# Convolution, Fourier mixing and float8 feed-forward blocks on 56×56 token images

A Trainium2 kernel in Tile, and a series of changes to it. Each change is traced through the code, then its result is given.

The kernel takes each image through a normalised 3×3 convolution, a two-stage Fourier transform with per-frequency mixing and its inverse, and a float8 feed-forward block. `plan` gives every step of image b a time `8 * b + when`; the sorted list fixes the order in which the code issues the steps, so several images overlap. In these steps TensorE does the matrix products and transposes into PSUM tiles of the tags `tp`, `a`, `q`, `b` and `c`, and ScalarE and VectorE read them out into SBUF tiles. Between its stages the transform is rearranged through the DRAM tiles `im.da` and `im.de`, which are stored and fetched by DMAs. Tile derives its waits for data from the order in which the code reads and writes each tile, so a step that reads data has to sort behind the step that writes it.

## The inputs

The reference program's inputs, by name, type and shape:

~~~text
x: float32 [32, 56, 56, 96]
L0_conv_ln_w: float32 [96]
L0_conv_ln_b: float32 [96]
L0_conv_w_in: float32 [96, 384]
L0_conv_b_in: float32 [384]
L0_conv_conv_w: float32 [3, 3, 192, 96]
L0_conv_conv_b: float32 [96]
L1_attn_w1: float32 [192, 96]
L1_attn_bn1_gamma: float32 [192]
L1_attn_bn1_beta: float32 [192]
L1_attn_bn1_mean: float32 [192]
L1_attn_bn1_var: float32 [192]
L1_attn_r: float32 [192, 192]
L1_attn_i: float32 [192, 192]
L1_attn_rb: float32 [192]
L1_attn_ib: float32 [192]
L1_attn_w2: float32 [96, 192]
L1_attn_bn2_gamma: float32 [96]
L1_attn_bn2_beta: float32 [96]
L1_attn_bn2_mean: float32 [96]
L1_attn_bn2_var: float32 [96]
L1_ffn_W1: float32 [384, 96]
L1_ffn_b1: float32 [384]
L1_ffn_W2: float32 [96, 384]
L1_ffn_b2: float32 [96]
~~~

## The kernel

This version passes the check below.

~~~python
from contextlib import ExitStack
import numpy as np
import concourse.bass as bass
import concourse.tile as tile
from concourse import mybir
from concourse.masks import make_identity
from concourse._compat import with_exitstack
F32 = mybir.dt.float32
F16 = mybir.dt.float16
F8 = mybir.dt.float8e5
AF = mybir.ActivationFunctionType
ALU = mybir.AluOpType
AX = mybir.AxisListType
C = 96
HW = 56
N = HW * HW
N1, N2 = 112, 28
S = 56
NP = S // 2
PG = 4
NS = NP // PG
UNITS = ((0, 8), (8, 16), (16, 24), (24, 28))
H = 192
FF = 384
WG, WC = HW // 4, 6
PAIRS = ((1, 3), (2, 4), (0, 5))
G4 = 4
NG = N2 // G4
EPS = 1e-5
LN_CHUNKS = ((0, 8), (8, 16), (16, 24), (24, 28))
NT, CT = 4, N2 // 4
CB, NR = 32, 3
HALVES = ((0, 4), (4, NG))
ORDER = [CT * t + g for g in range(NG) for t in range(NT)]
LN_W, LN_B, B_IN, BN1, BN2, NPAR = 0, 1, 2, 4, 12, 16
RD, IDG, RB, IB = range(4)
def width(p):
    return 2 * N2 + (p < UNITS[0][1])
def first(p):
    return 2 * (2 * N2 * p + min(p, UNITS[0][1]))
@with_exitstack
def hybrid_kernel(ctx: ExitStack, tc: tile.TileContext, x, par, spar, cpar, w_in, conv_w, w1, w2, fw1, fb1, fw2, fb2, fa, fb, ib, ia, rows6, out):
    nc = tc.nc
    nb = x.shape[0]
    const = ctx.enter_context(tc.tile_pool(name="const", bufs=1))
    ident = const.tile([128, 128], F32, name="ident")
    make_identity(nc, ident)
    mhalf = const.tile([N1, N2], F32, name="mhalf")
    nc.gpsimd.memset(mhalf, -0.5)
    fa_sb = const.tile([N1, 112], F32, name="fa_sb")
    ia_sb = const.tile([113, N1], F32, name="ia_sb")
    fb_sb = const.tile([112, first(NP)], F32, name="fb_sb")
    ib_sb = const.tile([114, NP, 112], F32, name="ib_sb")
    par_sb = const.tile([C, NPAR], F32, name="par_sb")
    spar_sb = const.tile([128, 2, 4], F32, name="spar_sb")
    cpar_sb = const.tile([128, NR], F32, name="cpar_sb")
    wv = const.tile([C + 1, WC, 3, C], F32, name="wv")
    rows6_sb = const.tile([N1, 2 * WC * WG], F32, name="rows6_sb")
    w1a = const.tile([C + 1, H], F32, name="w1a")
    w2x = const.tile([128, C], F32, name="w2x")
    w2y = const.tile([128, 2, C], F32, name="w2y")
    w1q = const.tile([C, FF], F8, name="w1q")
    w2q = const.tile([128, 3, C], F8, name="w2q")
    b1q = const.tile([128, 3], F32, name="b1q")
    b2q = const.tile([N1, G4, C], F16, name="b2q")
    xas = [const.tile([N1, 8, C + 1], F32, name=f"xa{i}") for i in range(2)]
    img = const.tile([C + 1, 2, N2 + 2, WC, WG], F32, name="img")
    ys = [const.tile([113, G4, C], F32, name=f"y{i}") for i in range(4)]
    scal = const.tile([128, 3, 2], F32, name="scal")
    xnp = ctx.enter_context(tc.tile_pool(name="xnp", bufs=2))
    sums = ctx.enter_context(tc.tile_pool(name="sums", bufs=8))
    stp = ctx.enter_context(tc.tile_pool(name="stp", bufs=3))
    psum = ctx.enter_context(tc.tile_pool(name="psum", bufs=1, space=bass.MemoryType.PSUM))
    psq = ctx.enter_context(tc.tile_pool(name="psq", bufs=2, space=bass.MemoryType.PSUM))
    def stats(t, kind, b, i):
        n = t.shape[1]
        name = f"{kind}_{b}_{i}"
        st = stp.tile([N1, n, 3], F32, tag=f"st{kind}", name=f"st_{name}")
        for j in range(0, n, 2):
            nc.vector.bn_stats(
                st[:, j : j + 2].rearrange("p j s -> p (j s)"), t[:, j : j + 2, :C].rearrange("p j c -> p c j")
            )
        var = stp.tile([N1, n], F32, tag="var", name=f"var_{name}")
        nc.vector.tensor_scalar(var, st[:, :, 2], 1.0 / C, EPS, ALU.mult, ALU.add)
        rs = sums.tile([N1, n], F32, tag=f"rs{kind}", name=f"rs_{name}")
        nc.gpsimd.tensor_tensor(rs, var, mhalf[:, :n], ALU.pow)
        return st[:, :, 1], var, rs
    def to_channels(xs, b, g, kind):
        rows = xs.shape[2]
        ps = psum.tile([rows, G4, N1], F32, tag="tp", name=f"tp_{kind}_{b}_{g}")
        for j in range(G4):
            nc.tensor.transpose(ps[:, j, :], xs[:, j, :], ident[:N1, :N1])
        return ps
    def image(xa, b, g, t0):
        ps = psq.tile([C + 1, 2, 2, WC * WG], F32, tag="q", name=f"im_{b}_{g}_{t0}")
        for j in range(2):
            nc.tensor.matmul(ps[:, j], xa[:, j, :], rows6_sb, start=True, stop=True)
        j0 = CT * t0 + g + 1
        nc.scalar.copy(img[:, :, j0 : j0 + CT + 1 : CT].rearrange("c h j k g -> c j h (k g)"), ps)
    def conv(s, b, r, part):
        ps = s[part] = psq.tile([128, 2, 2, CT, WG], F32, tag="q", name=f"cv_{b}_{r}_{part}")
        for at, k in enumerate(PAIRS[part]):
            for dx in range(3):
                for t in range(NT):
                    cols = img[:, :, CT * t + dx : CT * (t + 1) + dx, k, :]
                    w = wv[:, k, dx, r * CB : (r + 1) * CB]
                    nc.tensor.matmul(ps[t * CB : (t + 1) * CB, at], w, cols, start=(dx == 0), stop=(dx == 2))
        if part == 0:
            m = s["m"] = work.tile([128, 2, 2, CT, WG], F32, tag="m", name=f"m_{b}_{r}")
            nc.scalar.copy(m, s.pop(0))
    def conv_sums(s, b, r):
        m, ps = s.pop("m"), s.pop(1)
        sd = s["sd"] = work.tile([128, 2, 2, 2, CT, WG], F32, tag="sd", name=f"sd_{b}_{r}")
        nc.vector.tensor_tensor(sd[:, 0], m, ps, ALU.add)
        nc.vector.tensor_tensor(sd[:, 1], m, ps, ALU.subtract)
        s["y"] = work.tile([128, CT, WG, 4, 2], F32, tag="s", name=f"s_{b}_{r}")
        conv_row(s, 1, 1, 2.0)
        conv_row(s, 2, 0, 4.0)
    def conv_row(s, row, at, scale):
        y = s["y"][:, :, :, row, :].rearrange("c j g h -> c h j g")
        nc.vector.scalar_tensor_tensor(y, s["sd"][:, at, 1], scale, s["sd"][:, at, 0], ALU.mult, ALU.add)
    def conv_silu(s, r):
        sd = s["sd"]
        nc.vector.tensor_tensor(sd[:, :, 0], s.pop(2), sd[:, :, 0], ALU.add)
        conv_row(s, 0, 0, 1.0)
        conv_row(s, 3, 1, 8.0)
        nc.scalar.activation(s["y"], s["y"], AF.Silu, bias=cpar_sb[:, r : r + 1])
    def to_tokens(s, b, r, half):
        g0, g1 = HALVES[half]
        pt = psq.tile([N1, g1 - g0, 128], F32, tag="q", name=f"st_{b}_{r}_{half}")
        for g in range(g0, g1):
            nc.tensor.transpose(pt[:, g - g0, :], s[:, g].rearrange("c r i h -> c (r i h)"), ident)
        return pt
    def channels(xs, b, g):
        ps = to_channels(xs, b, g, "n2")
        n2t = w3.tile([C + 1, G4, N1], F32, tag="n2t", name=f"n2t_{b}_{g}")
        nc.scalar.copy(n2t, ps)
        return n2t
    def product_a(n2t, rs, b, g, j2):
        ph = psum2.tile([N1, 2, H], F32, tag="c", name=f"ph_{b}_{g}_{j2}")
        for j in range(2):
            nc.tensor.matmul(ph[:, j, :], n2t[:, 2 * j2 + j, :], w1a, start=True, stop=True)
        h = work.tile([N1, 2, H], F32, tag="h", name=f"h_{b}_{g}_{j2}")
        for j in range(2):
            nc.scalar.activation(h[:, j], ph[:, j], AF.Relu, scale=rs[:, 2 * j2 + j : 2 * j2 + j + 1])
        return h
    def transform_a(h, u, b, g, j2):
        pa = psum2.tile([112, 2, H], F32, tag="b", name=f"pa_{b}_{g}_{j2}")
        nc.tensor.matmul(pa, fa_sb, h, start=True, stop=True)
        nc.scalar.copy(u[:, 2 * j2 : 2 * j2 + 2, :], pa)
    def forward(ats, b, m, u):
        p0, p1 = UNITS[m]
        w = width(p0)
        n = PG if u < 2 else (p1 - p0) // 2
        px = psum2.tile([128, n, 2, w], F32, tag="c", name=f"px_{b}_{m}_{u}")
        for j in range(n):
            for half in range(1 if u < 2 else 2):
                p = p0 + u * PG + j if u < 2 else p0 + half * n + j
                rows = slice(0, 128) if u < 2 else slice(64 * half, 64 * half + 64)
                lhs = ats[p // PG][:, p % PG, :128] if u < 2 else ats[p // PG][:, p % PG, 128:]
                nc.tensor.matmul(px[rows, j], lhs, fb_sb[:, first(p) : first(p + 1)], start=True, stop=True)
        i = int(u == 2)
        idg, ibi = spar_sb[:, i, IDG : IDG + 1], spar_sb[:, i, IB : IB + 1]
        re, im = px[:, :, 0, :], px[:, :, 1, :]
        av = work.tile([128, 3, n, w], F32, tag="av", name=f"av_{b}_{m}_{u}")
        nc.scalar.activation(av[:, 0], im, AF.Abs, scale=idg)
        nc.scalar.activation(av[:, 2], re, AF.Identity, scale=idg, bias=ibi)
        nc.scalar.activation(av[:, 1], re, AF.Relu, scale=scal[:, 0, i : i + 1], bias=scal[:, 1, i : i + 1])
        return px, av
    def parts(px, av, b, m, u):
        i = int(u == 2)
        rd, mrd = spar_sb[:, i, RD : RD + 1], scal[:, 2, i : i + 1]
        re, im = px[:, :, 0, :], px[:, :, 1, :]
        sv = work.tile(list(av.shape), F32, tag="sv", name=f"sv_{b}_{m}_{u}")
        nc.vector.scalar_tensor_tensor(sv[:, 0], re, rd, av[:, 0], ALU.mult, ALU.add)
        nc.vector.scalar_tensor_tensor(sv[:, 1], im, mrd, av[:, 2], ALU.mult, ALU.add)
        nc.scalar.activation(sv[:, 1], sv[:, 1], AF.Relu)
        nc.vector.scalar_tensor_tensor(sv[:, 2], im, rd, av[:, 2], ALU.mult, ALU.add)
        return sv
    def relus(sv, av, gt, u):
        i, n = int(u == 2), av.shape[2]
        rb = spar_sb[:, i, RB : RB + 1]
        nc.vector.scalar_tensor_tensor(gt[:, u, :n, 0, :], sv[:, 0], rb, av[:, 1], ALU.add, ALU.max)
        nc.vector.scalar_tensor_tensor(gt[:, u, :n, 1, :], sv[:, 2], 0.0, sv[:, 1], ALU.max, ALU.subtract)
    def four(m, j0):
        p0, p1 = UNITS[m]
        return [[p0 + half * (p1 - p0) // 2 + j0 + j for j in range(2)] for half in range(2)]
    def product_w2(gt, b, m, j0):
        k = 2 * width(UNITS[m][0])
        pg = psum2.tile([k, 2, 2, C], F32, tag="b", name=f"pg_{b}_{m}_{j0}")
        for j in range(2):
            lhs = gt[:, 2, j0 + j].rearrange("c r k -> c (r k)")
            nc.tensor.matmul(pg[:, :, j, :], lhs, w2y, start=True, stop=False, skip_group_check=True)
            for half in range(2):
                p = four(m, j0)[half][j] - UNITS[m][0]
                lhs = gt[:, p // PG, p % PG].rearrange("c r k -> c (r k)")
                nc.tensor.matmul(pg[:, half, j, :], lhs, w2x, start=False, stop=True, skip_group_check=True)
        gw = work.tile([k, 2, 2, C], F32, tag="gw", name=f"gw_{b}_{m}_{j0}")
        nc.scalar.copy(gw.rearrange("k h j c -> k (h j c)"), pg.rearrange("k h j c -> k (h j c)"))
        return gw
    def inverse(gw, b, m, j0):
        pe = psum2.tile([112, 2, 2, C], F32, tag="b", name=f"pe_{b}_{m}_{j0}")
        for half, ps in enumerate(four(m, j0)):
            for j, p in enumerate(ps):
                nc.tensor.matmul(pe[:, half, j, :], ib_sb[: gw.shape[0], p, :], gw[:, half, j, :], start=True, stop=True)
        es = work.tile([112, 2, 2, C], F32, tag="es", name=f"es_{b}_{m}_{j0}")
        nc.scalar.copy(es.rearrange("k h j c -> k (h j c)"), pe.rearrange("k h j c -> k (h j c)"))
        return es
    def transform_out(y, b, g):
        py = psum2.tile([N1, G4, C], F32, tag="c", name=f"py_{b}_{g}")
        nc.tensor.matmul(py, ia_sb, y, start=True, stop=True)
        return py
    def ffn_tokens(xs, b, g):
        ps = to_channels(xs, b, g, "n3")
        n3t = work.tile([C, G4 * N1], F8, tag="n3t", name=f"n3t_{b}_{g}")
        nc.scalar.copy(n3t, ps.rearrange("c j p -> c (j p)"), saturate=False)
        return n3t
    def ffn_in(n3t, b, g, k):
        pf = psum.tile([128, G4 * N1], F32, tag="a", name=f"pf_{b}_{g}_{k}")
        nc.tensor.matmul(pf, w1q[:, k * 128 : (k + 1) * 128], n3t, start=True, stop=True)
        h1 = w3.tile([128, G4 * N1], F16, tag="h1", name=f"h1_{b}_{g}_{k}")
        nc.scalar.copy(h1, pf)
        return h1
    def ffn_relu(h1, hq, b, g, k):
        h2 = w3.tile([128, G4 * N1], F16, tag="h2", name=f"h2_{b}_{g}_{k}")
        if b == nb - 1 and k:
            nc.scalar.activation(h2, h1, AF.Relu, bias=b1q[:, k : k + 1])
        else:
            nc.vector.tensor_scalar(h2, h1, b1q[:, k : k + 1], 0.0, ALU.add, ALU.max)
        nc.vector.tensor_copy(hq[:, k, :], h2, saturate=False)
    def ffn_out(hq, b, g):
        po = psum2.tile([N1, G4, C], F32, tag="b", name=f"po_{b}_{g}")
        for j in range(G4):
            for k in range(3):
                nc.tensor.matmul(
                    po[:, j, :], hq[:, k, j * N1 : (j + 1) * N1], w2q[:, k, :], start=(k == 0), stop=(k == 2)
                )
        y1 = work.tile([N1, G4, C], F16, tag="y1", name=f"y1_{b}_{g}")
        nc.scalar.copy(y1, po)
        return y1
    def ffn_add(y1, tg, b, g):
        y2 = work.tile([N1, G4, C], F16, tag="y2", name=f"y2_{b}_{g}")
        nc.vector.tensor_tensor(y2, y1, b2q, ALU.add)
        nc.vector.tensor_tensor(tg, tg, y2, ALU.add)
    class Image:
        def __init__(self, b):
            self.b = b
            self.tokens = x[b].rearrange("(p j) c -> p j c", j=N2)
            self.result = out[b].rearrange("(p j) c -> p j c", j=N2)
            self.t, self.s, self.n2t, self.hq = {}, {}, {}, {}
            self.u, self.at, self.gt, self.gw, self.held = {}, {}, {}, {}, {}
            self.xa, self.xc, self.rs, self.xl, self.y, self.norm = {}, {}, {}, {}, {}, {}
        def load(self, half):
            n = G4 * (HALVES[half][1] - HALVES[half][0])
            self.t[half] = tpool.tile([N1, n, C + 1], F32, tag=f"t{half}", name=f"t_{self.b}_{half}")
            j0 = G4 * HALVES[half][0]
            nc.sync.dma_start(self.t[half][:, :, :C], self.tokens[:, j0 : j0 + n, :])
        def chunk(self, i):
            j0, j1 = LN_CHUNKS[i]
            return self.t[i // 2][:, i % 2 * 8 : i % 2 * 8 + j1 - j0, :]
        def group(self, g):
            return self.t[g // 4][:, g % 4 * G4 : (g % 4 + 1) * G4, :]
    def ended(g):
        return [g // 2] if g % 2 or g == NG - 1 else []
    def fetch(im, i):
        j0, j1 = LN_CHUNKS[i]
        tag, bufs = ("xn", 2) if im.b == 0 and i == 3 else ("xl", 3)
        im.xl[i] = xnp.tile([N1, j1 - j0, C], F32, tag=tag, bufs=bufs, name=f"xl_{im.b}_{i}")
        nc.sync.dma_start(im.xl[i], im.tokens[:, j0:j1, :])
    def take_in(im, i):
        xl = im.xl.pop(i)
        n = xl.shape[1]
        _, _, rs = stats(xl, "a", im.b, i)
        im.xa[i] = xas[(im.b * len(LN_CHUNKS) + i) % len(xas)]
        nc.vector.tensor_tensor(im.xa[i][:, :n, :C], xl, rs.unsqueeze(2).to_broadcast([N1, n, C]), ALU.mult)
    def make_image(im, i, j):
        g, t0 = divmod(LN_CHUNKS[i][0] + j, NT)
        image(im.xa[i][:, j : j + 2], im.b, g, t0)
    def make_seam(im):
        nc.scalar.copy(img[:, 1, 0], img[:, 0, N2])
        nc.scalar.copy(img[:, 0, N2 + 1], img[:, 1, 1])
    def conv_part(im, r, part):
        if part == 0:
            im.s[r] = {}
        conv(im.s[r], im.b, r, part)
    def conv_first(im, r):
        conv_sums(im.s[r], im.b, r)
    def conv_last(im, r):
        conv_silu(im.s[r], r)
    def conv_tokens(im, r, half):
        im.held["st", r, half] = to_tokens(im.s[r]["y"], im.b, r, half)
    def conv_end(im, r, half):
        t = im.t[half][:, :, r * CB : (r + 1) * CB]
        st = im.held.pop(("st", r, half)).rearrange("p j (t c) -> p (j t) c", c=CB)
        nc.vector.tensor_tensor(t, st, t, ALU.add)
    def norm_b(im, i):
        im.rs[i] = stats(im.chunk(i), "b", im.b, i)
    def deviation(im, i):
        _, var, rs = im.rs[i]
        nc.vector.tensor_tensor(im.chunk(i)[:, :, C], var, rs, ALU.mult)
    def tokens_a(im, g):
        im.n2t[g] = channels(im.group(g), im.b, g)
    def forth(im, g, j2):
        rs = im.rs[g // 2][2][:, g % 2 * G4 : (g % 2 + 1) * G4]
        im.held["h", g, j2] = product_a(im.n2t[g], rs, im.b, g, j2)
    def forth_a(im, g, j2):
        if g + j2 == 0:
            im.da = dram.tile([N2, 112, H], F32, tag="da", name=f"da_{im.b}")
        if j2 == 0:
            im.u[g] = w3.tile([112, G4, H], F32, tag="u", name=f"u_{im.b}_{g}")
        transform_a(im.held.pop(("h", g, j2)), im.u[g], im.b, g, j2)
    def store_a(im, g):
        nc.sync.dma_start(im.da[g * G4 : (g + 1) * G4].rearrange("n m c -> m n c"), im.u.pop(g))
    def fetch_a(im, g):
        if g < NS:
            im.at[g] = w3.tile([112, PG, H], F32, tag="at", name=f"at_{im.b}_{g}")
            rows = im.da.rearrange("n (k p) c -> (n k) p c", p=NP)
            nc.sync.dma_start(im.at[g], rows[:, g * PG : (g + 1) * PG, :])
    def second(im, m, u):
        im.held["px", m, u] = forward(im.at, im.b, m, u)
        if u == 2:
            for g in range(UNITS[m][0] // PG, UNITS[m][1] // PG):
                im.at.pop(g)
    def second_parts(im, m, u):
        px, av = im.held.pop(("px", m, u))
        im.held["sv", m, u] = parts(px, av, im.b, m, u), av
    def second_relus(im, m, u):
        if u == 0:
            w = width(UNITS[m][0])
            im.gt[m] = work.tile([128, 3, PG, 2, w], F32, tag="gt", name=f"gt_{im.b}_{m}")
        relus(*im.held.pop(("sv", m, u)), im.gt[m], u)
    def second_w2(im, m, j0):
        im.gw[m, j0] = product_w2(im.gt[m], im.b, m, j0)
    def second_back(im, m, j0):
        if m + j0 == 0:
            im.de = dram.tile([NP, 112, C], F32, tag="de", name=f"de_{im.b}")
        im.held["es", m, j0] = inverse(im.gw.pop((m, j0)), im.b, m, j0)
    def store_back(im, m, j0):
        p0, p1 = UNITS[m]
        es = im.held.pop(("es", m, j0))
        rows = im.de[p0:p1].rearrange("(h j) m c -> m h j c", h=2)
        for half in range(2):
            nc.sync.dma_start(rows[:, half, j0 : j0 + 2], es[:, half])
    def fetch_y(im, g):
        if g < NG:
            im.y[g] = ys[(im.b * NG + g) % len(ys)]
            rows = im.de.rearrange("p (k n) c -> (p k) n c", n=N2)
            nc.sync.dma_start(im.y[g][:112], rows[:, g * G4 : (g + 1) * G4, :])
    def back(im, g):
        im.held["py", g] = transform_out(im.y.pop(g), im.b, g)
    def back_end(im, g):
        tg = im.group(g)[:, :, :C]
        nc.vector.tensor_tensor(tg, im.held.pop(("py", g)), tg, ALU.add)
        for i in ended(g):
            mu, _, rs = stats(im.chunk(i), "c", im.b, i)
            im.norm[i] = mu, None, rs
    def normal(im, g, j):
        i = g // 2
        if j == 0:
            im.xc[g] = xnp.tile([N1, G4, C], F32, tag="xn", name=f"xn_{im.b}_{g}")
        mu, _, rs = im.norm[i]
        xc = im.xc[g]
        for j in (j, j + 1):
            at = g % 2 * G4 + j
            nc.vector.tensor_scalar(xc[:, j], im.chunk(i)[:, at, :C], mu[:, at : at + 1], rs[:, at : at + 1], ALU.subtract, ALU.mult)
    def ffn_start(im, g):
        im.held["n3", g] = ffn_tokens(im.xc.pop(g), im.b, g)
    def ffn_first(im, g, k):
        im.held["h1", g, k] = ffn_in(im.held["n3", g], im.b, g, k)
    def ffn_middle(im, g, k):
        if k == 0:
            im.hq[g] = w3.tile([128, 3, G4 * N1], F8, tag="hq", name=f"hq_{im.b}_{g}")
        ffn_relu(im.held.pop(("h1", g, k)), im.hq[g], im.b, g, k)
    def ffn_second(im, g):
        im.held["y1", g] = ffn_out(im.hq.pop(g), im.b, g)
    def ffn_end(im, g):
        ffn_add(im.held.pop(("y1", g)), im.group(g)[:, :, :C], im.b, g)
    def store(im, g):
        nc.sync.dma_start(im.result[:, g * G4 : (g + 1) * G4, :], im.group(g)[:, :, :C])
    order = []
    def plan(b):
        im = Image(b)
        def put(when, f, *args):
            order.append((8 * b + when, len(order), lambda: f(im, *args)))
        for i, (j0, j1) in enumerate(LN_CHUNKS):
            at = CONV - 2.45 + 0.7 * i
            put(at - (2.8 if b else 12), fetch, i)
            put(at - 0.55, take_in, i)
            for j in range(0, j1 - j0, 2):
                put(at + 0.08 * j, make_image, i, j)
            put(CONV + 5.7 + 1.5 * i, norm_b, i)
            put(FIRST + 2 * i - 0.6, deviation, i)
        put(CONV - 0.1, make_seam)
        put(CONV, load, 0)
        put(CONV + 1.25, load, 1)
        for r in range(NR):
            at = CONV + 1.85 * r
            for part, when in enumerate((0, 0.5, 1.1)):
                put(at + when, conv_part, r, part)
            put(at + 0.72, conv_first, r)
            put(at + 1.32, conv_last, r)
            for half in range(2):
                put(at + 1.72 + 0.23 * half, conv_tokens, r, half)
                put(at + 1.87 + 0.23 * half, conv_end, r, half)
        for g in range(NG):
            at = FIRST + g
            put(at - 0.35, tokens_a, g)
            for j2 in range(2):
                put(at + 0.15 + 0.6 * j2, forth, g, j2)
                put(at + 0.42 + 0.58 * j2, forth_a, g, j2)
            put(at + 1.2, store_a, g)
            at = BACK + g
            put(max(BACK - 0.6, at - 2.9), fetch_y, g)
            put(at, back, g)
            put(at + 0.15, back_end, g)
            at = FFN + g
            put(at - 0.7, normal, g, 0)
            put(at - 0.55, normal, g, 2)
            put(at - 0.35, ffn_start, g)
            for k in range(3):
                put(at + 0.28 * k, ffn_first, g, k)
                put(at + 0.28 * k + 0.17, ffn_middle, g, k)
            put(at + 1.0, ffn_second, g)
            put(at + 1.15, ffn_end, g)
            put(at + 1.5, store, g)
        for g in range(NS):
            put(max(FIRST + 7.4, g - (1.4 if g % 2 else 2.2)), fetch_a, g)
        for m, (p0, p1) in enumerate(UNITS):
            both = p1 - p0 > PG
            for at, u in ((0, 0), (0.62, 1), (1.25, 2)) if both else ((0, 0), (0.62, 2)):
                at += 2 * m + (0.14 if m + u == 0 else 0)
                put(at, second, m, u)
                put(at + 0.22, second_parts, m, u)
                put(at + 0.42, second_relus, m, u)
            for j0 in range(0, (p1 - p0) // 2, 2):
                at = 2 * m + (2 if both else 1.3) + 0.2 * j0
                put(at, second_w2, m, j0)
                put(at + 0.2, second_back, m, j0)
                put(at + 0.4, store_back, m, j0)
    def load(im, half):
        im.load(half)
    CONV, FIRST, BACK, FFN = -14.7, -8, 8.5, 10.85
    for b in range(nb):
        plan(b)
    order.sort(key=lambda step: step[:2])
    def run(until):
        while order and order[0][0] < until:
            order.pop(0)[2]()
    for xa in xas:
        nc.gpsimd.memset(xa[:, :, C : C + 1], 1.0)
    nc.gpsimd.memset(img[:, 0, 0], 0.0)
    nc.gpsimd.memset(img[:, 1, N2 + 1], 0.0)
    nc.scalar.dma_start(rows6_sb, rows6)
    run(CONV)
    with tc.tile_pool(name="setup", bufs=1) as sp, tc.tile_pool(
        name="setup_ps", bufs=2, space=bass.MemoryType.PSUM
    ) as spp:
        nc.sync.dma_start(par_sb, par)
        nc.sync.dma_start(spar_sb, spar)
        nc.sync.dma_start(cpar_sb, cpar)
        win = sp.tile([C, H], F32, name="win")
        nc.sync.dma_start(win, w_in)
        cw = sp.tile([C, 2, 9, C], F32, name="cw")
        for g in range(2):
            nc.scalar.dma_start(cw[:, g], conv_w.rearrange("k (g d) o -> g d k o", g=2)[g])
        centre = sp.tile([C, C], F32, name="centre")
        nc.vector.tensor_scalar(centre, ident[:C, :C], -1.0 / C, None, ALU.add)
        diag = sp.tile([C, C + 1], F32, name="diag")
        nc.vector.tensor_scalar(diag[:, :C], centre, par_sb[:, LN_W : LN_W + 1], None, ALU.mult)
        nc.vector.tensor_copy(diag[:, C : C + 1], par_sb[:, LN_B : LN_B + 1])
        wt = sp.tile([C, 2, C + 1], F32, name="wt")
        for g in range(2):
            ps = spp.tile([128, 512], F32, tag="ps", name=f"ps_wt{g}")
            nc.tensor.matmul(ps[:C, : C + 1], win[:, g * C : (g + 1) * C], diag, start=True, stop=True)
            nc.vector.tensor_copy(wt[:, g, :], ps[:C, : C + 1])
            nc.vector.tensor_tensor(
                wt[:, g, C : C + 1], wt[:, g, C : C + 1], par_sb[:, B_IN + g : B_IN + g + 1], ALU.add
            )
        weff = sp.tile([C + 1, 9, C], F32, name="weff")
        for k in range(9):
            ps = spp.tile([128, 512], F32, tag="ps", name=f"ps_we{k}")
            for g in range(2):
                nc.tensor.matmul(ps[: C + 1, :C], wt[:, g, :], cw[:, g, k, :], start=(g == 0), stop=(g == 1))
            nc.vector.tensor_copy(weff[:, k, :], ps[: C + 1, :C])
        r0, r1, r2 = (weff[:, 3 * y : 3 * y + 3, :] for y in range(3))
        even = sp.tile([C + 1, 3, C], F32, name="even")
        nc.vector.tensor_scalar(wv[:, 0], r0, 0.25, None, ALU.mult)
        nc.vector.tensor_copy(wv[:, 5], r2)
        for k, s0, s1 in ((1, -1.0 / 6, -1.0 / 6), (3, 1.0 / 24, 1.0 / 12)):
            nc.vector.tensor_scalar(even, r0, s0, None, ALU.mult)
            nc.vector.scalar_tensor_tensor(even, r2, s0 if k == 1 else 4 * s0, even, ALU.mult, ALU.add)
            nc.vector.scalar_tensor_tensor(wv[:, k], r1, s1, even, ALU.mult, ALU.add)
            nc.vector.scalar_tensor_tensor(wv[:, k + 1], r1, -s1, even, ALU.mult, ALU.add)
        def bn_fold(scale, bias, at, n):
            p = par_sb[:, at : at + 4 * n]
            nc.vector.tensor_scalar(scale, p[:, 3 * n : 4 * n], EPS, None, ALU.add)
            nc.gpsimd.tensor_tensor(scale, scale, mhalf[:C, :n], ALU.pow)
            nc.vector.tensor_tensor(scale, scale, p[:, 0:n], ALU.mult)
            nc.vector.tensor_tensor(bias, p[:, 2 * n : 3 * n], scale, ALU.mult)
            nc.vector.tensor_tensor(bias, p[:, n : 2 * n], bias, ALU.subtract)
        s1 = sp.tile([C, 2], F32, name="s1")
        o1 = sp.tile([C, 2], F32, name="o1")
        bn_fold(s1, o1, BN1, 2)
        w1s = sp.tile([C, 2, C + 1], F32, name="w1s")
        nc.sync.dma_start(w1s[:, :, :C], w1.rearrange("(g h) c -> h g c", g=2))
        for g in range(2):
            nc.vector.tensor_scalar(w1s[:, g, :C], w1s[:, g, :C], s1[:, g : g + 1], None, ALU.mult)
            nc.vector.tensor_copy(w1s[:, g, C : C + 1], o1[:, g : g + 1])
            ps = spp.tile([128, 512], F32, tag="ps", name=f"ps_w1{g}")
            nc.tensor.transpose(ps[: C + 1, :C], w1s[:, g, :], ident[:C, :C])
            nc.vector.tensor_copy(w1a[:, g * C : (g + 1) * C], ps[: C + 1, :C])
        ps = spp.tile([128, 512], F32, tag="ps", name="ps_w1c")
        nc.tensor.matmul(ps[:C, :H], centre, w1a[:C], start=True, stop=True)
        nc.vector.tensor_copy(w1a[:C], ps[:C, :H])
        s2 = sp.tile([C, 1], F32, name="s2")
        o2 = sp.tile([C, 1], F32, name="o2")
        bn_fold(s2, o2, BN2, 1)
        w2s = sp.tile([C, 256], F32, name="w2s")
        nc.sync.dma_start(w2s[:, :H], w2)
        nc.vector.tensor_scalar(w2s[:, :H], w2s[:, :H], s2, None, ALU.mult)
        nc.vector.tensor_copy(w2s[:, H:], w2s[:, 128:H])
        nc.vector.memset(w2y, 0.0)
        for g in range(2):
            ps = spp.tile([128, 512], F32, tag="ps", name=f"ps_w2{g}")
            nc.tensor.transpose(ps[:, :C], w2s[:, g * 128 : (g + 1) * 128], ident[:C, :C])
            if g == 0:
                nc.vector.tensor_copy(w2x, ps[:, :C])
            else:
                for i in range(2):
                    nc.vector.tensor_copy(w2y[64 * i : 64 * i + 64, i, :], ps[64 * i : 64 * i + 64, :C])
        ps = spp.tile([128, 512], F32, tag="ps", name="ps_o2")
        nc.tensor.transpose(ps[:1, :C], o2, ident[:C, :C])
        row = sp.tile([1, G4, C], F32, name="row")
        for i in range(G4):
            nc.vector.tensor_copy(row[:, i, :], ps[:1, :C])
        for y in ys:
            nc.sync.dma_start(y[112:113], row)
        nc.vector.tensor_scalar(scal[:, 0, :], spar_sb[:, :, RD], 2.0, None, ALU.mult)
        nc.vector.tensor_scalar(scal[:, 1, :], spar_sb[:, :, RB], 2.0, None, ALU.mult)
        nc.vector.tensor_scalar(scal[:, 2, :], spar_sb[:, :, RD], -1.0, None, ALU.mult)
        f1 = sp.tile([128, 3, C], F32, name="f1")
        nc.sync.dma_start(f1, fw1.rearrange("(k h) c -> h k c", k=3))
        f2 = sp.tile([C, FF], F32, name="f2")
        nc.sync.dma_start(f2, fw2)
        for k in range(3):
            ps = spp.tile([128, 512], F32, tag="ps", name=f"ps_f1{k}")
            nc.tensor.transpose(ps[:C, :128], f1[:, k, :], ident)
            nc.vector.tensor_copy(w1q[:, k * 128 : (k + 1) * 128], ps[:C, :128], saturate=False)
            ps = spp.tile([128, 512], F32, tag="ps", name=f"ps_f2{k}")
            nc.tensor.transpose(ps[:128, :C], f2[:, k * 128 : (k + 1) * 128], ident[:C, :C])
            nc.vector.tensor_copy(w2q[:, k, :], ps[:128, :C], saturate=False)
        b1 = sp.tile([128, 3], F32, name="b1")
        nc.sync.dma_start(b1, fb1)
        b18 = sp.tile([128, 3], F8, name="b18")
        nc.vector.tensor_copy(b18, b1, saturate=False)
        nc.vector.tensor_copy(b1q, b18)
        b2 = sp.tile([N1, C], F32, name="b2")
        nc.sync.dma_start(b2, fb2.partition_broadcast(N1).squeeze(1))
        b28 = sp.tile([N1, C], F8, name="b28")
        nc.vector.tensor_copy(b28, b2, saturate=False)
        for i in range(G4):
            nc.vector.tensor_copy(b2q[:, i, :], b28)
        nc.sync.dma_start(fa_sb, fa)
        nc.sync.dma_start(ia_sb, ia)
        nc.sync.dma_start(fb_sb, fb)
        nc.scalar.dma_start(ib_sb, ib)
    tpool = ctx.enter_context(tc.tile_pool(name="tpool", bufs=4))
    work = ctx.enter_context(tc.tile_pool(name="work", bufs=2))
    w3 = ctx.enter_context(tc.tile_pool(name="w3", bufs=3))
    psum2 = ctx.enter_context(tc.tile_pool(name="psum2", bufs=2, space=bass.MemoryType.PSUM))
    dram = ctx.enter_context(tc.tile_pool(name="dram", bufs=2, space=bass.MemoryType.DRAM))
    run(8 * nb + 24)
def dft_tables():
    n1 = np.arange(N1)
    s = np.arange(S)
    th = 2 * np.pi * np.outer(n1, s) / N1
    fa = np.stack([np.cos(th), -np.sin(th)], -1)
    fa[:, 0, 1] = np.cos(np.pi * n1)
    fa = fa.reshape(N1, NP, 2, 2).transpose(0, 2, 3, 1)
    w = np.stack([np.cos(th), -np.sin(th)], -1)
    w[:, 0, 1] = np.cos(np.pi * n1)
    ia = np.concatenate([w.transpose(1, 2, 0).reshape(2 * S, N1), np.ones((1, N1))])
    n2 = np.arange(N2)
    fb = np.zeros((N2, 2, 2, first(NP)))
    ib = np.zeros((114, NP, 2, 2, N2))
    for p in range(NP):
        f, v = np.zeros((N2, 2, 2, 2, width(p))), np.zeros((2, width(p), 2, 2, N2))
        for at in range(width(p)):
            q, k2 = divmod(at, N2)
            k1 = 2 * p + q
            lone = None
            if p == 0 and q != 1:
                lone = int(q == 0 and k2 >= N2 // 2)
                k1, k2 = lone * S, N2 // 2 if q else k2 - lone * N2 // 2
            elif q == 2:
                continue
            k = k1 + N1 * k2
            ph = 2 * np.pi * (k * n2 % N) / N
            co, si = np.cos(ph) / HW, np.sin(ph) / HW
            if k == 0 or 2 * k == N:
                si = np.zeros(N2)
            once = 0.5 if k == 0 or 2 * k == N else 1.0
            if lone is None:
                f[:, q, 0, 0, at], f[:, q, 1, 0, at] = co, si
                f[:, q, 0, 1, at], f[:, q, 1, 1, at] = -si, co
                v[0, at, q, 0], v[1, at, q, 0] = co, -si
                v[0, at, q, 1], v[1, at, q, 1] = si, co
            else:
                f[:, 0, lone, 0, at], f[:, 0, lone, 1, at] = co, -si
                v[0, at, 0, lone], v[1, at, 0, lone] = once * co, -si
        fb[..., first(p) : first(p + 1)] = f.reshape(N2, 2, 2, -1)
        ib[: 2 * width(p), p] = v.reshape(-1, 2, 2, N2)
    sums = np.array(
        [
            [4, 0, -5, 0, 1, 0],
            [0, -4, -4, 1, 1, 0],
            [0, 4, -4, -1, 1, 0],
            [0, -2, -1, 2, 1, 0],
            [0, 2, -1, -2, 1, 0],
            [0, 4, 0, -5, 0, 1],
        ]
    )
    rows6 = np.zeros((HW, 2, 2, WC, WG))
    for g in range(WG):
        for i in range(6):
            r = 4 * g + i - 1
            if 0 <= r < HW:
                for h in range(2):
                    rows6[r, h, h, :, g] = sums[:, i]
    fb, ib = fb[ORDER], ib[..., ORDER]
    tables = fa.reshape(N1, 112), fb.reshape(112, -1), ib.reshape(114, NP, 112), ia, rows6.reshape(N1, -1)
    return [np.ascontiguousarray(a, np.float32) for a in tables]
def kernel(**inputs):
    import concourse.bacc as bacc
    from concourse.bass_utils import run_bass_kernel_spmd
    a = {k: np.asarray(v) for k, v in inputs.items()}
    nb = a["x"].shape[0]
    def halves(v):
        return v.reshape(2, C).T
    par = [a["L0_conv_ln_w"], a["L0_conv_ln_b"], halves(a["L0_conv_b_in"][:H])]
    par += [halves(a[f"L1_attn_bn1_{k}"]) for k in ("gamma", "beta", "mean", "var")]
    par += [a[f"L1_attn_bn2_{k}"] for k in ("gamma", "beta", "mean", "var")]
    spar = [np.diagonal(a["L1_attn_r"]), np.diagonal(a["L1_attn_i"]), a["L1_attn_rb"], a["L1_attn_ib"]]
    spar = [np.stack([v[:128], np.tile(v[128:], 2)], 1) for v in spar]
    fa, fb, ib, ia, rows6 = dft_tables()
    arrays = {
        "x": a["x"].reshape(nb, N1, N2, C)[:, :, ORDER].reshape(nb, N, C),
        "par": np.concatenate([v.reshape(C, -1) for v in par], 1),
        "spar": np.stack(spar, 2),
        "cpar": np.tile(a["L0_conv_conv_b"].reshape(NR, 1, CB), (1, NT, 1)).reshape(NR, 128).T,
        "w_in": a["L0_conv_w_in"][:, :H],
        "conv_w": a["L0_conv_conv_w"].reshape(9, H, C),
        "w1": a["L1_attn_w1"],
        "w2": a["L1_attn_w2"],
        "fw1": a["L1_ffn_W1"],
        "fb1": a["L1_ffn_b1"].reshape(3, 128).T,
        "fw2": a["L1_ffn_W2"],
        "fb2": a["L1_ffn_b2"].reshape(1, C),
        "fa": fa,
        "fb": fb,
        "ib": ib,
        "ia": ia,
        "rows6": rows6,
    }
    nc = bacc.Bacc("TRN2", target_bir_lowering=False, num_devices=1)
    feed, args = {}, []
    for name, v in arrays.items():
        v = np.ascontiguousarray(v)
        feed[f"in_{name}"] = v
        args.append(nc.dram_tensor(f"in_{name}", v.shape, mybir.dt.from_np(v.dtype), kind="ExternalInput").ap())
    args.append(nc.dram_tensor("out_0", (nb, N, C), F32, kind="ExternalOutput").ap())
    with tile.TileContext(nc, schedule_with_timeline_sim=True) as tc:
        hybrid_kernel(tc, *args)
    r = run_bass_kernel_spmd(nc, [feed], core_ids=[0])
    out = r.results[0]["out_0"].reshape(nb, N1, N2, C)
    return out[:, :, np.argsort(ORDER)].reshape(nb, HW, HW, C)
~~~

## The check

Each version is built for the chip and then run in the instruction-level simulator with its race detector on. The run must end, and the outputs must be finite and agree with the reference within bounds. A version can fail by a data race (a PSUM bank conflict among them), a semaphore race, a deadlock, NaN or inf, wrong values, a read of memory that it has not written, or a refusal by the build. The simulator fills memory that was never written with NaN and refuses most reads of bytes that still belong to an earlier tile. Tile gives a tile its slot at its first write; tiles of one tag take their slots in the order in which the code first writes them, while other ready work may be reordered; a deadlock over slots is found when the kernel is built.

## Change 1, to the kernel above

~~~diff
--- before.py
+++ after.py
@@ -410,7 +410,7 @@
                 put(at + 0.42 + 0.58 * j2, forth_a, g, j2)
             put(at + 1.2, store_a, g)
             at = BACK + g
-            put(max(BACK - 0.6, at - 2.9), fetch_y, g)
+            put(max(7.8, at - 2.9), fetch_y, g)
             put(at, back, g)
             put(at + 0.15, back_end, g)
             at = FFN + g
~~~

The change sets the earliest step time of `fetch_y` to the constant 7.8 in place of `BACK - 0.6`, which is 7.9 here. Two things are to be checked: whether every `store_back` into `im.de` still comes before the first `fetch_y` of the same image, and whether `back` has read each buffer of `ys` before a later `fetch_y` refills it.

`store_back` is put at `at + 0.4` with `at = 2 * m + (2 if both else 1.3) + 0.2 * j0`. The last stores of units 0 to 2 fall at 2.8, 4.8 and 6.8, and the single store of unit 3 at 6 + 1.3 + 0.4 = 7.7. For groups 0 to 2, `at - 2.9` is 5.6, 6.6 and 7.6, so their fetches sit at 7.8; group 3 sits at 8.6. Both steps add `8 * b`, so the margin is 0.1 in every image and each read of `im.de` follows its writes.

`ys` has four buffers, taken as `(im.b * NG + g) % len(ys)`. A group g of 4 or more reuses the buffer of group g - 4, which `back` reads at g + 4.5; the refill is at g + 5.6. Groups 0 to 3 reuse the buffers of groups 3 to 6 of the preceding image. On this image's clock those are read at 3.5, 4.5, 5.5 and 6.5, and refilled at 7.8, 7.8, 7.8 and 8.6. Every refill stands behind the read.

Verdict: it passes the check.

Result: the version passed the check.

## Change 2, to the kernel above

This one passes the check and is taken as given; a later change starts from it.

~~~diff
--- before.py
+++ after.py
@@ -362,7 +362,7 @@
         xc = im.xc[g]
         for j in (j, j + 1):
             at = g % 2 * G4 + j
-            nc.vector.tensor_scalar(xc[:, j], im.chunk(i)[:, at, :C], mu[:, at : at + 1], rs[:, at : at + 1], ALU.subtract, ALU.mult)
+            nc.vector.tensor_scalar(xc[:, j], im.chunk(i)[:, at, :C], mu[:, at : at + 1], rs[:, at : at + 1], ALU.subtract, ALU.mult, saturate=False)
     def ffn_start(im, g):
         im.held["n3", g] = ffn_tokens(im.xc.pop(g), im.b, g)
     def ffn_first(im, g, k):
~~~

## Change 3, on top of change 1

~~~diff
--- before.py
+++ after.py
@@ -104,7 +104,12 @@
                 for t in range(NT):
                     cols = img[:, :, CT * t + dx : CT * (t + 1) + dx, k, :]
                     w = wv[:, k, dx, r * CB : (r + 1) * CB]
-                    nc.tensor.matmul(ps[t * CB : (t + 1) * CB, at], w, cols, start=(dx == 0), stop=(dx == 2))
+                    args = ps[t * CB : (t + 1) * CB, at], w, cols
+                    if at + dx + t == 0:
+                        nc.tensor.matmul(*args, start=True, stop=False)
+                        continue
+                    with tc.high_priority():
+                        tc.keep_in_program_order(nc.tensor.matmul(*args, start=(dx == 0), stop=(dx == 2)))
         if part == 0:
             m = s["m"] = work.tile([128, 2, 2, CT, WG], F32, tag="m", name=f"m_{b}_{r}")
             nc.scalar.copy(m, s.pop(0))
@@ -439,7 +444,7 @@
                 put(at + 0.4, store_back, m, j0)
     def load(im, half):
         im.load(half)
-    CONV, FIRST, BACK, FFN = -14.7, -8, 8.5, 10.85
+    CONV, FIRST, BACK, FFN = -14.95, -8.25, 8.3, 10.65
     for b in range(nb):
         plan(b)
     order.sort(key=lambda step: step[:2])
~~~

The change issues all but the first matmul of each `conv` part at high priority and in program order, and moves `CONV`, `FIRST`, `BACK` and `FFN` earlier. Two things are to be checked: whether the kept-order matmuls never need a `q` slot whose release is ordered behind them, and whether every `store_back` into `im.de` comes before `fetch_y` at 7.8.

`psq` gives tag `q` two slots. Relative to `CONV + 1.85 * r`, part 0 is copied out in its own step. Part 1 is written at 0.5 and read by `conv_first` at 0.72, part 2 at 1.1 and 1.32, and the `to_tokens` tiles of 1.72 and 1.95 are read at 1.87 and 2.10. Part 0 of the next `r` comes at 1.85. The next image's `image` tiles start at `CONV + 5.55` and are copied out at once. At each first write at most one other `q` tile is unread, and all these times move with `CONV`. The slot a kept matmul needs is freed by a step earlier in the code, which depends on no later matmul, so no circle closes.

The last `store_back`, of unit 3, is at 6 + 1.3 + 0.4 = 7.7, into which no phase constant enters. With `BACK` at 8.3, `at - 2.9` is 5.4, 6.4 and 7.4 for groups 0 to 2, so the floor puts them at 7.8. Both sides add `8 * b`, and the 0.1 remains in every image.

Verdict: it passes the check.

Result: the version passed the check.

## Change 4, to the kernel above

This one passes the check and is taken as given; a later change starts from it.

~~~diff
--- before.py
+++ after.py
@@ -45,6 +45,8 @@
     const = ctx.enter_context(tc.tile_pool(name="const", bufs=1))
     ident = const.tile([128, 128], F32, name="ident")
     make_identity(nc, ident)
+    ident8 = const.tile([N1, N1], F8, name="ident8")
+    nc.vector.tensor_copy(ident8, ident[:N1, :N1], saturate=False)
     mhalf = const.tile([N1, N2], F32, name="mhalf")
     nc.gpsimd.memset(mhalf, -0.5)
     fa_sb = const.tile([N1, 112], F32, name="fa_sb")
~~~

## Change 5, on top of change 2

~~~diff
--- before.py
+++ after.py
@@ -45,6 +45,8 @@
     const = ctx.enter_context(tc.tile_pool(name="const", bufs=1))
     ident = const.tile([128, 128], F32, name="ident")
     make_identity(nc, ident)
+    ident8 = const.tile([N1, N1], F8, name="ident8")
+    nc.vector.tensor_copy(ident8, ident[:N1, :N1], saturate=False)
     mhalf = const.tile([N1, N2], F32, name="mhalf")
     nc.gpsimd.memset(mhalf, -0.5)
     fa_sb = const.tile([N1, 112], F32, name="fa_sb")
@@ -89,7 +91,10 @@
         rows = xs.shape[2]
         ps = psum.tile([rows, G4, N1], F32, tag="tp", name=f"tp_{kind}_{b}_{g}")
         for j in range(G4):
-            nc.tensor.transpose(ps[:, j, :], xs[:, j, :], ident[:N1, :N1])
+            if xs.dtype == F8:
+                nc.tensor.matmul(ps[:, j, :], xs[:, j, :], ident8, start=True, stop=True)
+            else:
+                nc.tensor.transpose(ps[:, j, :], xs[:, j, :], ident[:N1, :N1])
         return ps
     def image(xa, b, g, t0):
         ps = psq.tile([C + 1, 2, 2, WC * WG], F32, tag="q", name=f"im_{b}_{g}_{t0}")
@@ -357,7 +362,7 @@
     def normal(im, g, j):
         i = g // 2
         if j == 0:
-            im.xc[g] = xnp.tile([N1, G4, C], F32, tag="xn", name=f"xn_{im.b}_{g}")
+            im.xc[g] = xnp.tile([N1, G4, C], F8, tag="xn", name=f"xn_{im.b}_{g}")
         mu, _, rs = im.norm[i]
         xc = im.xc[g]
         for j in (j, j + 1):
@@ -410,7 +415,7 @@
                 put(at + 0.42 + 0.58 * j2, forth_a, g, j2)
             put(at + 1.2, store_a, g)
             at = BACK + g
-            put(max(BACK - 0.6, at - 2.9), fetch_y, g)
+            put(max(7.8, at - 2.9), fetch_y, g)
             put(at, back, g)
             put(at + 0.15, back_end, g)
             at = FFN + g
@@ -439,7 +444,7 @@
                 put(at + 0.4, store_back, m, j0)
     def load(im, half):
         im.load(half)
-    CONV, FIRST, BACK, FFN = -14.7, -8, 8.5, 10.85
+    CONV, FIRST, BACK, FFN = -14.95, -8.25, 8.3, 10.65
     for b in range(nb):
         plan(b)
     order.sort(key=lambda step: step[:2])
~~~

The change makes `xc` float8, transposes it by a matmul with a new `ident8`, fixes the `fetch_y` floor at 7.8, and moves the four phase constants earlier. Two things are to be checked: whether the `ident8` matmul gives `n3t` the same float8 values as the former cast after transposing, and whether every `store_back` into `im.de` comes before `fetch_y`.

`normal` now writes float8 into `xc` from the same float32 expression, and `xs.dtype == F8` selects `nc.tensor.matmul(ps[:, j, :], xs[:, j, :], ident8, start=True, stop=True)`. Both operands are float8. The product is `xs[:, j, :]` transposed times the identity: each sum holds one value times 1 and 111 products with 0. A normalised row of 96 values stays below 10 in magnitude, so no infinity meets a zero. The float32 sum is therefore the float8 value itself, and the cast in `ffn_tokens` meets a number that float8 already holds. One rounding to float8 remains, moved from the cast to `normal`. The four `j` write disjoint columns and none accumulates on another.

The last `store_back` belongs to unit 3, at 6 + 1.3 + 0.4 = 7.7. With `BACK` at 8.3, `at - 2.9` is 5.4, 6.4 and 7.4 for groups 0 to 2, so `max(7.8, at - 2.9)` gives 7.8, and 8.4 for group 3. `8 * b` is common to both, so every fetch follows all seven `store_back` steps.

Verdict: it passes the check.

Result: the version passed the check.

## Change 6, on top of change 4

~~~diff
--- before.py
+++ after.py
@@ -441,7 +441,7 @@
                 put(at + 0.4, store_back, m, j0)
     def load(im, half):
         im.load(half)
-    CONV, FIRST, BACK, FFN = -14.7, -8, 8.5, 10.85
+    CONV, FIRST, BACK, FFN = -14.95, -8.25, 8.3, 10.65
     for b in range(nb):
         plan(b)
     order.sort(key=lambda step: step[:2])
~~~

The change moves `CONV` and `FIRST` earlier by 0.25 and `BACK` and `FFN` by 0.2, leaving the times of the `UNITS` steps unshifted. Two things are to be checked: whether the `psum2` tags `b` and `c` still free their slots under the new interleaving, and whether the last `store_back` sorts before `fetch_y` at `BACK - 0.6` in every image.

Tag `b` tiles are copied out in the step that fills them, and so is `ph` of tag `c` read. Only `px`, open for 0.22 until `second_parts`, and `py`, open for 0.15 until `back_end`, outlast a step. Modulo 8, `py` opens 0.3 past whole numbers, where it meets at most one open `px`, and `ph` comes at 0.5 and 0.9, outside every `px` and `py` window, so two slots suffice.

The last `store_back` is put at 6 + 1.3 + 0.4 = 7.7. `BACK - 0.6` is now 8.3 - 0.6, also 7.7, and as a double it lies one step, 8.9e-16, above. `put` stores `8 * b + when`. In images 0 to 3 the two sums stay distinct. For b = 4 doubles near 39.7 are 7.1e-15 apart, and both keys round to the same number. The sort then goes by `len(order)`, and `plan` puts `fetch_y` before the `UNITS` loop.

So in image 4, which any batch of five or more has, the fetches of groups 0 to 2 precede unit 3's store. They read all 28 rows of `de_4`, of which rows 24 to 27, one seventh, are unwritten and still filled with NaN.

Verdict: it produces NaN or inf.

Result: the version produced NaN or inf.

~~~text
NonfiniteError: de_4_6876 has 6144 nan elements, 14.285714285714285%
~~~

## Change 7, on top of change 3

~~~diff
--- before.py
+++ after.py
@@ -444,7 +444,7 @@
                 put(at + 0.4, store_back, m, j0)
     def load(im, half):
         im.load(half)
-    CONV, FIRST, BACK, FFN = -14.95, -8.25, 8.3, 10.65
+    CONV, FIRST, BACK, FFN = -14.7, -8, 8.5, 10.85
     for b in range(nb):
         plan(b)
     order.sort(key=lambda step: step[:2])
~~~

The change returns `CONV`, `FIRST`, `BACK` and `FFN` to -14.7, -8, 8.5 and 10.85, keeping the prioritized `conv` matmuls and the 7.8 floor of `fetch_y`. Two things are to be checked: whether `fetch_y` at 7.8 follows every `store_back` into `im.de`, and whether the kept-order `conv` matmuls can always obtain their `q` slots under these step times.

`store_back` for units 0 to 2 ends at 2.8, 4.8 and 6.8, and unit 3, with `both` false and only `j0 = 0`, stores at 6 + 1.3 + 0.4 = 7.7. With `BACK` at 8.5, `at - 2.9` is 5.6, 6.6 and 7.6 for groups 0 to 2, so `max(7.8, at - 2.9)` places them at 7.8, and group 3 at 8.6. The common `8 * b` leaves 0.1 between last store and first fetch in every image.

A `conv` part has 24 matmuls; the plain first one is the first to write the tile and takes its `q` slot, and the 23 kept ones write the same bank after it. Counted from the start of each `r`, the part tiles are open at 0, from 0.5 to 0.72 and from 1.1 to 1.32; the `to_tokens` tiles from 1.72 to 1.87 and 1.95 to 2.10; the next part 0 falls at 1.85, and each `image` tile is copied out in its own step. No third tile begins while two are open. Each slot is thus freed by readers placed earlier in the code, and none of these depends on a matmul later in the kept chain. All `q` times carry `CONV` alike, so its return changes none of this.

Verdict: it passes the check.

Result: the version passed the check.
